# A change to a kernel

A Trainium2 kernel in raw Bass. Each change is traced through the code before it is run; then its result is given, and at the end why.

## The inputs

From the reference program:

~~~python
kernel_name = 'mk_adaln_d2_jaxref_r8_8990a8'
~~~

The reference program's inputs, by name, type and shape:

~~~text
L0_attn_hidden_states: float32 [4, 1024, 128]
L0_attn_Wq: float32 [128, 1024]
L0_attn_Wk: float32 [128, 256]
L0_attn_Wv: float32 [128, 256]
L0_attn_Wo: float32 [1024, 128]
L0_ffn_gate_w: float32 [8, 128]
L0_ffn_w1: float32 [8, 128, 352]
L0_ffn_w2: float32 [8, 176, 128]
L0_c: float32 [4, 128]
L0_wmod: float32 [128, 768]
L1_attn_W_in: float32 [128, 256]
L1_attn_conv_w: float32 [128, 1, 4]
L1_attn_conv_b: float32 [128]
L1_attn_W_xproj: float32 [128, 33]
L1_attn_log_A: float32 [128, 16]
L1_attn_D_param: float32 [128]
L1_attn_W_out: float32 [128, 128]
L1_ffn_router_w: float32 [128, 8]
L1_ffn_w1: float32 [8, 128, 512]
L1_ffn_w2: float32 [8, 512, 128]
L1_ffn_bias: float32 [1, 1, 128]
L1_c: float32 [4, 128]
L1_wmod: float32 [128, 768]
~~~

## The kernel

This version passes the check below. Parts that the changes do not touch are left out, as marked.

~~~python
from contextlib import ExitStack
import numpy as np
import concourse.bass as bass
from concourse import mybir
F32 = mybir.dt.float32
F32R = mybir.dt.float32r
BF16 = mybir.dt.bfloat16
ALU = mybir.AluOpType
ACT = mybir.ActivationFunctionType
AX = mybir.AxisListType.X
P = 128
BATCH, SEQ, HID = 4, 1024, 128
TOK = BATCH * SEQ
TILES = TOK // P
TPB = SEQ // P
BANK = 512
H, HKV, D = 16, 4, 64
E0, F0 = 8, 176
E1, F1 = 8, 512
NST = 16
TAPS = 4
CAPACITY = TOK // E1
THETA = 10000.0
EPS = 1e-5
NEG = -1e30
class Count:
    def __init__(self, sem):
        self.sem, self.value = sem, 0
class Queues:
    ENGINES = ("tensor", "vector", "scalar", "gpsimd", "sync")
    def __init__(self, nc, ctx):
        self.nc, self.ctx = nc, ctx
        self.todo = {e: [] for e in self.ENGINES}
        self.counts = {}
        self.met = {}
    def count(self, name):
        if name not in self.counts:
            self.counts[name] = Count(self.ctx.enter_context(self.nc.semaphore(name)))
        return self.counts[name]
    def put(self, engine, issue, wait=(), signal=None, step=1):
        todo = self.todo[engine]
        for name, value in wait:
            if self.met.get((engine, name), 0) < value:
                self.met[engine, name] = value
                todo.append((None, self.counts[name].sem, value))
        if signal is None:
            todo.append((issue, None, 0))
            return None
        count = self.count(signal)
        count.value += step
        todo.append((issue, count.sem, step))
        return signal, count.value
    def pe(self, issue, wait=(), signal=None):
        return self.put("tensor", issue, wait, signal)
    def dve(self, issue, wait=(), signal=None):
        return self.put("vector", issue, wait, signal)
    def act(self, issue, wait=(), signal=None):
        return self.put("scalar", issue, wait, signal)
    def pool(self, issue, wait=(), signal=None):
        return self.put("gpsimd", issue, wait, signal)
    def dma(self, out, in_, signal, wait=(), engine="sync"):
        if in_.dtype == F32R:
            out, in_ = out.bitcast(F32), in_.bitcast(F32)
        return self.put(engine, lambda e: e.dma_start(out, in_), wait, signal, 16)
    def run(self):
        todo, self.todo = self.todo, {e: [] for e in self.ENGINES}
        def emit(e, items):
            for issue, sem, n in items:
                if issue is None:
                    e.wait_ge(sem, n)
                elif sem is None:
                    issue(e)
                else:
                    issue(e).then_inc(sem, n)
        with self.nc.Block() as block:
            for name in self.ENGINES:
                if todo[name]:
                    def body(e, items=todo[name]):
                        emit(e, items)
                    {"tensor": block.tensor, "vector": block.vector, "scalar": block.scalar,
                     "gpsimd": block.gpsimd, "sync": block.sync}[name](body)
def modulation(q, nc, layer, c_t, wmod, mod_t, gate_bc):
    with ExitStack() as ctx:
        ct = ctx.enter_context(nc.sbuf_tensor(f"ct{layer}", [P, BATCH], F32))
        sct = ctx.enter_context(nc.sbuf_tensor(f"sct{layer}", [P, BATCH], F32))
        wm = ctx.enter_context(nc.sbuf_tensor(f"wm{layer}", [P, 6 * HID], F32))
        sign = ctx.enter_context(nc.sbuf_tensor(f"sign{layer}", [P, BATCH, HID], F32))
        size = ctx.enter_context(nc.sbuf_tensor(f"size{layer}", [P, BATCH, HID], F32))
        ps_col = ctx.enter_context(nc.psum_tensor(f"ps_col{layer}", [P, 6, BATCH], F32))
        ps_row = [ctx.enter_context(nc.psum_tensor(f"ps_row{layer}{w}", [P, BATCH, HID], F32)) for w in range(2)]
        in_c = q.dma(ct[:, :], c_t, "mod_in")
        in_w = q.dma(wm[:, :], wmod, "mod_in")
        got_c = q.act(lambda e: e.activation(sct[:, :], ct[:, :], ACT.Silu), [in_w], "mod_silu")
        for j in range(6):
            cols = q.pe(lambda e, j=j: e.matmul(ps_col[:, j, :], wm[:, j * HID:(j + 1) * HID], sct[:, :],
                                                start=True, stop=True), [got_c, in_w], "mod_pe")
        t = q.dve(lambda e: e.tensor_copy(mod_t[:, :, :], ps_col[:, :, :]), [cols], "mod_dve")
        for j in (1, 4):
            q.dve(lambda e, j=j: e.tensor_scalar(mod_t[:, j, :], ps_col[:, j, :], 1.0, None, ALU.add), [t], "mod_dve")
        for w, j in enumerate((2, 5)):
            for b in range(BATCH):
                rows = q.pe(lambda e, w=w, j=j, b=b: e.matmul(
                    ps_row[w][:, b, :], sct[:, b:b + 1].to_broadcast([P, P]), wm[:, j * HID:(j + 1) * HID],
                    start=True, stop=True), (), "mod_pe")
            t = q.dve(lambda e, w=w: e.tensor_scalar(sign[:, :, :], ps_row[w][:, :, :], 0.0, 2.0, ALU.is_ge, ALU.mult),
                      [rows, t], "mod_dve")
            t = q.dve(lambda e: e.tensor_scalar(sign[:, :, :], sign[:, :, :], -1.0, None, ALU.add), [t], "mod_dve")
            t = q.dve(lambda e, w=w: e.tensor_tensor(size[:, :, :], ps_row[w][:, :, :], sign[:, :, :], ALU.mult),
                      [t], "mod_dve")
            t = q.dve(lambda e, w=w: e.scalar_tensor_tensor(gate_bc[w][:, :, :], size[:, :, :], 0.25, sign[:, :, :],
                                                            ALU.max, ALU.mult), [t], "mod_dve")
        q.run()
def layernorm_t(q, nc, name, x, mod_t, shift, scale, h_t, ident, eps):
    with ExitStack() as ctx:
        stats = ctx.enter_context(nc.sbuf_tensor(f"stats{name}", [P, TILES, 6], F32))
        mv = ctx.enter_context(nc.sbuf_tensor(f"mv{name}", [P, TILES, 2], F32))
        std = ctx.enter_context(nc.sbuf_tensor(f"std{name}", [P, TILES], F32))
        rstd = ctx.enter_context(nc.sbuf_tensor(f"rstd{name}", [P, TILES], F32))
        nmr = ctx.enter_context(nc.sbuf_tensor(f"nmr{name}", [P, TILES], F32))
        xn = ctx.enter_context(nc.sbuf_tensor(f"xn{name}", [P, TILES, HID], F32))
        ps = [ctx.enter_context(nc.psum_tensor(f"ps_ln{name}{i}", [P, BANK], F32)) for i in range(4)]
        for i in range(TILES):
            t = q.dve(lambda e, i=i: e.bn_stats(stats[:, i, :], x[:, i, :]), (), "ln_stats")
        for i in range(TILES):
            t = q.dve(lambda e, i=i: e.bn_aggr(mv[:, i, :], stats[:, i, :]), [t], "ln_stats")
        t_std = q.act(lambda e: e.activation(std[:, :], mv[:, :, 1], ACT.Sqrt, bias=eps[:, 0:1]), [t], "ln_std")
        t = q.dve(lambda e: e.reciprocal(rstd[:, :], std[:, :]), [t_std], "ln_stats")
        t = q.dve(lambda e: e.scalar_tensor_tensor(nmr[:, :], mv[:, :, 0], -1.0, rstd[:, :], ALU.mult, ALU.mult),
                  [t], "ln_stats")
        free = [None] * 4
        for i in range(TILES):
            put = q.dve if i % 2 else q.pool
            t_n = put(lambda e, i=i: e.tensor_scalar(xn[:, i, :], x[:, i, :], rstd[:, i:i + 1], nmr[:, i:i + 1],
                                                     ALU.mult, ALU.add), [t], "ln_norm_dve" if i % 2 else "ln_norm_pool")
            n = i // 4
            w = [t_n] + ([free[n % 4]] if i % 4 == 0 and free[n % 4] else [])
            t_t = q.pe(lambda e, i=i, n=n: e.transpose(ps[n % 4][:, (i % 4) * P:(i % 4 + 1) * P], xn[:, i, :],
                                                       ident[:, :]), w, "ln_tr")
            if i % 4 == 3:
                b = i // TPB
                cols = slice(n * BANK, (n + 1) * BANK)
                if n % 2:
                    free[n % 4] = q.dve(lambda e, n=n, b=b, cols=cols: e.tensor_scalar(
                        h_t[:, cols], ps[n % 4][:, :], mod_t[:, scale, b:b + 1], mod_t[:, shift, b:b + 1],
                        ALU.mult, ALU.add), [t_t], "ln_out_dve")
                else:
                    free[n % 4] = q.act(lambda e, n=n, b=b, cols=cols: e.activation(
                        h_t[:, cols], ps[n % 4][:, :], ACT.Identity, bias=mod_t[:, shift, b:b + 1],
                        scale=mod_t[:, scale, b:b + 1]), [t_t], "ln_out_act")
        q.run()
def attention(q, nc, a, h_t, gate_bc, ident, ident_b):
    G = H // HKV
    NPAIR = G // 2
    NQB = SEQ // P
    NCH = SEQ // BANK
    x = h_t[:, :].rearrange("p (t n) -> p t n", n=HID)
    with ExitStack() as ctx:
        def sb(name, shape, dt=F32):
            return ctx.enter_context(nc.sbuf_tensor(name, shape, dt))
        def pb(name, shape):
            return ctx.enter_context(nc.psum_tensor(name, shape, F32))
# ... lines 162 to 210 left out
        state = {"at": 0, "m_free": [], "o_free": [], "v_done": {}}
        def take(n):
            if state["at"] + n > 4:
                state["at"] = 0
            i = state["at"]
            state["at"] = (i + n) % 4
            return range(i, i + n), ring[:, i * BANK:(i + n) * BANK], sum((ring_free[j] for j in range(i, i + n)), [])
        def release(banks, tokens):
            for j in banks:
                ring_free[j] = tokens
# ... lines 221 to 224 left out
        def project(g):
# ... lines 226 to 228 left out
            def begin_v():
# ... lines 230 to 238 left out
                state["v_done"][g] = t
            def begin(weights, c):
                n = state["rotations"] = state.get("rotations", -1) + 1
                i = n % 2
                banks, ps, free = take(1)
                cols = slice(b * SEQ + c * BANK, b * SEQ + (c + 1) * BANK)
                cc = slice(c * BANK, (c + 1) * BANK)
                t = q.pe(lambda e: e.matmul(ps, weights, h_t[:, cols], start=True, stop=True), [loaded] + free, "proj_pe")
                old = state.get(("split", i), [])
                q.dve(lambda e: e.tensor_tensor(rot[i][:, :], ps, cos[:, cc], ALU.mult), [t] + old, "rot_dve")
                t = q.dve(lambda e: e.stream_shuffle(other[i][:, :], ps, [k ^ 1 for k in range(32)]), (), "rot_dve")
                release(banks, [t])
                t = q.pool(lambda e: e.tensor_tensor(other[i][:, :], other[i][:, :], sin[:, cc], ALU.mult), [t], "rot_pool")
                t = q.pool(lambda e: e.tensor_tensor(rot[i][:, :], rot[i][:, :], other[i][:, :], ALU.add), [t], "rot_pool")
                return i, t
            def begin_k(c):
                begun.append((split_k, c, *begin(wk[:, kv, :, :], c)))
            def begin_q(pair, c):
                w0 = (kv * NPAIR + pair) * P
                begun.append((split_q(pair), c, *begin(wq[:, w0:w0 + P], c)))
# ... lines 259 to 272 left out
            def split_q(pair):
                def run(c, i, t):
                    cc = slice(c * BANK, (c + 1) * BANK)
                    hi = []
                    for odd in range(2):
                        lo = D if odd else 0
                        h = 2 * pair + odd
                        t_hi = q.dve(lambda e, lo=lo, h=h: e.tensor_copy(x1[buf][lo:lo + D, h, cc], rot[i][lo:lo + D, :]),
                                     [t] + x_free.get((g - 2, pair), []), "q_split")
                        hi.append(t_hi)
                        ready_x[g, h, c] = q.dma(x2[buf][lo:lo + D, h, cc], x1[buf][lo:lo + D, h, cc],
                                                 f"x2_q{buf}", [t_hi, consts] + x_free.get((g - 2, pair), []))
                    for odd in range(2):
                        lo, far = (D, 0) if odd else (0, D)
                        h = 2 * pair + odd
                        t = q.dve(lambda e, lo=lo, far=far, h=h: e.tensor_tensor(
                            x1[buf][far:far + D, h, cc], rot[i][lo:lo + D, :], x1[buf][lo:lo + D, h, cc].bitcast(F32),
                            ALU.subtract), [hi[odd]], "q_split")
                        ready_x[g, h] = [t]
                    state["split", i] = [t]
                return run
            def split():
                f, c, i, t = begun.pop(0)
                f(c, i, t)
            def both(f, *args):
                def run():
                    f(*args)
                    if len(begun) > 1:
                        split()
                return run
# ... lines 303 to 306 left out
        def first_pass(g):
# ... lines 308 to 310 left out
            def exp_of(i):
                banks, ps, n, col, t_m = waiting.pop(0)
                t_e = q.act(lambda e: e.activation(ps[:, 0:n], ps[:, 0:n], ACT.Exp, bias=neg_m[buf][:, col:col + 1],
                                                   accum_out=row_l[buf][:, col:col + 1]), [t_m], "s1_exp")
                release(banks, [t_e])
                state["last_exp"] = t_e
            def unit(h, qb):
                def run():
                    n = (qb + 1) * P
                    banks, ps, free = take(-(-n // BANK))
                    col = h * NQB + qb
                    qs = slice(qb * P, (qb + 1) * P)
                    first = True
                    for c0 in range(0, n, BANK):
                        c1 = min(c0 + BANK, n)
                        diag = c1 == n
                        q.pe(lambda e, c0=c0, c1=c1: e.matmul(ps[:, c0:c1], x1[buf][:, h, qs], k1[g % 3][:, c0:c1],
                                                              start=True, stop=False),
                             (ready_k[g] + ready_x[g, h] + free) if first else ())
                        q.pe(lambda e, c0=c0, c1=c1, diag=diag: e.matmul(
                            ps[:, c0:c1], x1[buf][:, h, qs], kl_dup[:, c0:c1], start=False, stop=not diag))
                        first = False
                    t = q.pe(lambda e: e.matmul(ps[:, n - P:n], ident_b[:, :], mask_b[:, 0, :], start=False, stop=True),
                             [t_mask], "s1_pe")
                    t_m = q.dve(lambda e: e.tensor_reduce(neg_m[buf][:, col:col + 1], ps[:, 0:n], AX, ALU.max, negate=True),
                                [t] + state.get(("lse_free", g - 2), []), "s1_max")
                    a_done[g] = [t]
                    waiting.append((banks, ps, n, col, t_m))
                    if len(waiting) > 1:
                        exp_of(0)
# ... lines 341 to 368 left out
        def second_pass(g):
# ... lines 370 to 380 left out
            def product():
                (pair, c, kb, off, _, last), t_p, n = pending.pop(0)
                w = BANK - off
                for odd in range(2):
                    wait = [t_p[odd]] + ([state["v_done"][g]] + state["o_free"] if kb == 0 else [])
                    t = q.pe(lambda e, odd=odd: e.matmul(
                        ps_o[odd * D:(odd + 1) * D, off:BANK], v[buf][:, kb, :],
# ... lines 388 to 395 left out
            def step(item):
                def run():
                    pair, c, kb, off, diag, last = item
                    w = BANK - off
                    q0 = c * BANK + off
                    n = state.setdefault("steps", 0)
                    state["steps"] += 1
                    tokens = []
                    for odd in range(2):
                        h = 2 * pair + odd
                        ks = slice(kb * P, (kb + 1) * P)
                        wait = state.get(("s_free", odd), []) + state["rows", buf] + [ready_x[g, G - 1, NCH - 1]]
                        q.pe(lambda e, odd=odd, h=h, ks=ks: e.matmul(
                            ps_s[odd][:, 0:w], k1[g % 3][:, ks], x1[buf][:, h, q0:q0 + w], start=True, stop=False), wait)
                        t = q.pe(lambda e, odd=odd, h=h, ks=ks: e.matmul(
                            ps_s[odd][:, 0:w], k2[g % 3][odd][:, ks], x2[buf][:, h, q0:q0 + w], start=False, stop=not diag),
                            (), None if diag else "s2_pe")
                        if diag:
                            t = q.pe(lambda e, odd=odd: e.matmul(ps_s[odd][:, 0:P], ident_b[:, :], mask_b[:, 1, :],
                                                                 start=False, stop=True), (), "s2_pe")
                        t = q.act(lambda e, odd=odd: e.activation(prob[2 * (n % 2) + odd][:, 0:w], ps_s[odd][:, 0:w],
                                                                  ACT.Exp), [t] + state.get(("prob", n % 2), []), "s2_exp")
                        state["s_free", odd] = [t]
                        tokens.append(t)
                    x_free[g, pair] = [("s2_pe", q.counts["s2_pe"].value)]
                    if pending:
                        product()
                    pending.append((item, tokens, n))
# ... lines 424 to 429 left out
        def output(b):
            x_in = q.dma(x[:, b * TPB:(b + 1) * TPB, :], a["x"][b].rearrange("(t p) n -> p t n", p=P), f"x_again{b % 2}",
                         [h_done[b]])
            for n in range(TPB // 4):
# ... lines 434 to 445 left out
                state["m_free"] = [t_s]
                state["res"] = [q.pool(lambda e, tile=tile: e.tensor_tensor(
                    x[:, tile:tile + 4, :], x[:, tile:tile + 4, :], scaled[:, :, :], ALU.add), [t_s, x_in], "wo_add")]
            state["wo_pe"] = [t]
        h_done = {}
        groups = BATCH * HKV
        order = []
        def spread(steps, start):
            total = sum(cost for cost, _ in steps)
            used = 0.0
            for cost, step in steps:
                order.append((start + used / total, step))
                used += cost
            return total
        for g in range(groups):
            def projected(g=g):
                h_done[g // HKV] = ("proj_pe", q.counts["proj_pe"].value)
            turn = project(g)
            before_pair_1 = sum(cost for cost, _ in turn[:2 * NCH])
            total = spread(turn + [(0.0, projected)] + first_pass(g), g)
            lag = before_pair_1 / total
            spread(second_pass(g), g + 1 + lag - 1e-6)
        for _, step in sorted(order, key=lambda item: item[0]):
            step()
        q.run()
def route(q, nc, name, ctx, h_t, gate, loaded, iota, tri, capacity):
    NE = 8
    shape = [P, TILES, NE]
    combine = ctx.enter_context(nc.sbuf_tensor(f"combine{name}", shape, F32))
    with ExitStack() as own:
        def sb(n, s=shape):
            return own.enter_context(nc.sbuf_tensor(f"{n}{name}", s, F32))
        ps = own.enter_context(nc.psum_tensor(f"ps_route{name}", shape, F32))
        prob, tmp, cand = sb("r_prob"), sb("r_tmp"), sb("r_cand")
        mask = [sb("r_mask0"), sb("r_mask1")]
        top = [sb("r_top0", [P, TILES]), sb("r_top1", [P, TILES])]
        red = sb("r_red", [P, TILES])
        for i in range(TILES):
            t = q.pe(lambda e, i=i: e.matmul(ps[:, i, :], h_t[:, i * P:(i + 1) * P], gate[:, :], start=True, stop=True),
                     [loaded], "route_pe")
        chain = [t]
        def dve(f):
            chain[0] = q.dve(f, [chain[0]], "route_dve")
        def over(v):
            return v[:, :].rearrange("p (t o) -> p t o", o=1).to_broadcast(shape)
        io = iota[:, :].rearrange("p (o n) -> p o n", o=1).to_broadcast(shape)
        dve(lambda e: e.tensor_reduce(red[:, :], ps[:, :, :], AX, ALU.max))
        dve(lambda e: e.tensor_tensor(tmp[:, :, :], ps[:, :, :], over(red), ALU.subtract))
        chain[0] = q.act(lambda e: e.activation(tmp[:, :, :], tmp[:, :, :], ACT.Exp), [chain[0]], "route_exp")
        dve(lambda e: e.tensor_reduce(red[:, :], tmp[:, :, :], AX, ALU.add))
        dve(lambda e: e.reciprocal(red[:, :], red[:, :]))
        dve(lambda e: e.tensor_tensor(prob[:, :, :], tmp[:, :, :], over(red), ALU.mult))
        dve(lambda e: e.tensor_copy(tmp[:, :, :], prob[:, :, :]))
        for k in range(2):
            m, tp = mask[k], top[k]
            dve(lambda e, tp=tp: e.tensor_reduce(tp[:, :], tmp[:, :, :], AX, ALU.max))
            dve(lambda e, tp=tp: e.tensor_tensor(cand[:, :, :], tmp[:, :, :], over(tp), ALU.is_equal))
            dve(lambda e: e.tensor_scalar(cand[:, :, :], cand[:, :, :], -float(NE), float(NE), ALU.mult, ALU.add))
            dve(lambda e: e.tensor_tensor(cand[:, :, :], cand[:, :, :], io, ALU.add))
            dve(lambda e: e.tensor_reduce(red[:, :], cand[:, :, :], AX, ALU.min))
            dve(lambda e, m=m: e.tensor_tensor(m[:, :, :], io, over(red), ALU.is_equal))
            if k == 0:
                dve(lambda e, m=m: e.scalar_tensor_tensor(tmp[:, :, :], m[:, :, :], -2.0, tmp[:, :, :], ALU.mult, ALU.add))
        if capacity is None:
            dve(lambda e: e.tensor_tensor(red[:, :], top[0][:, :], top[1][:, :], ALU.add))
            dve(lambda e: e.tensor_scalar(red[:, :], red[:, :], 1e-20, None, ALU.add))
            dve(lambda e: e.reciprocal(red[:, :], red[:, :]))
            for k in range(2):
                dve(lambda e, k=k: e.tensor_tensor(top[k][:, :], top[k][:, :], red[:, :], ALU.mult))
        else:
            ones = sb("r_ones", [P, P])
            t_one = q.pool(lambda e: e.memset(ones[:, :], 1.0), (), "route_pool")
            ps_rank = own.enter_context(nc.psum_tensor(f"ps_rank{name}", shape, F32))
            ps_tot = own.enter_context(nc.psum_tensor(f"ps_tot{name}", shape, F32))
            run_a, run_b = sb("r_run_a"), sb("r_run_b")
            for k in range(2):
                t = q.pe(lambda e, k=k: e.matmul(ps_rank[:, :, :], tri[:, :], mask[k][:, :, :], start=True, stop=True),
                         [chain[0], t_one], "rank_pe")
                chain[0] = q.pe(lambda e, k=k: e.matmul(ps_tot[:, :, :], ones[:, :], mask[k][:, :, :], start=True, stop=True),
                                (), "rank_pe")
                dve(lambda e: e.memset(run_a[:, 0:1, :], 0.0))
                dve(lambda e: e.tensor_copy(run_a[:, 1:TILES, :], ps_tot[:, 0:TILES - 1, :]))
                src, dst = run_a, run_b
                s = 1
                while s < TILES:
                    dve(lambda e, s=s, src=src, dst=dst: e.tensor_copy(dst[:, 0:s, :], src[:, 0:s, :]))
                    dve(lambda e, s=s, src=src, dst=dst: e.tensor_tensor(
                        dst[:, s:TILES, :], src[:, s:TILES, :], src[:, 0:TILES - s, :], ALU.add))
                    src, dst = dst, src
                    s *= 2
                dve(lambda e, src=src: e.tensor_tensor(src[:, :, :], src[:, :, :], ps_rank[:, :, :], ALU.add))
                dve(lambda e, src=src, k=k: e.scalar_tensor_tensor(mask[k][:, :, :], src[:, :, :], float(capacity),
                                                                   mask[k][:, :, :], ALU.is_lt, ALU.mult))
        dve(lambda e: e.tensor_tensor(tmp[:, :, :], mask[0][:, :, :], over(top[0]), ALU.mult))
        dve(lambda e: e.tensor_tensor(cand[:, :, :], mask[1][:, :, :], over(top[1]), ALU.mult))
        dve(lambda e: e.tensor_tensor(combine[:, :, :], tmp[:, :, :], cand[:, :, :], ALU.add))
        q.run()
    return combine
def experts(q, nc, name, x, h_t, combine, gate_bc, up, down, fp, gated, bias_bc):
    NE = 8
    NCHUNK = TOK // BANK
    NF = 2 if gated else 4
    with ExitStack() as ctx:
        def sb(n, s):
            return ctx.enter_context(nc.sbuf_tensor(f"{n}{name}", s, F32))
        hid = [sb(f"hid{i}", [fp, NF, BANK]) for i in range(2)]
        silu = [sb(f"silu{i}", [fp, BANK]) for i in range(2)]
        acc = [sb(f"acc{i}", [P, 4, HID]) for i in range(2)]
        part = [sb(f"part{i}", [P, 4, HID]) for i in range(2)]
        ps_up = [ctx.enter_context(nc.psum_tensor(f"ps_up{name}{i}", [P, 2, BANK], F32)) for i in range(3)]
        ps_dn = [ctx.enter_context(nc.psum_tensor(f"ps_dn{name}{i}", [P, 4, HID], F32)) for i in range(2)]
        up_free, dn_free = [[], [], []], [[], []]
        hid_free, part_free, silu_free = [[], []], [[], []], [[], []]
        acc_done = {}
        units = [(n, e) for n in range(NCHUNK) for e in range(NE)]
        made = {}
        def up_stage(k):
            n, e = units[k]
            cols = slice(n * BANK, (n + 1) * BANK)
            for j in range(2):
                r = (2 * k + j) % 3
# ... lines 567 to 584 left out
        def down_stage(k):
            n, e = units[k]
            ps = ps_dn[k % 2]
            for i in range(4):
                for f in range(NF):
                    t = q.pe(lambda en, i=i, f=f: en.matmul(ps[:, i, :], hid[k % 2][:, f, i * P:(i + 1) * P], down(e, f),
                                                            start=f == 0, stop=f == NF - 1),
                             [made[k]] + dn_free[k % 2] if i == 0 and f == 0 else (), "dn_pe" if i == 3 and f == NF - 1 else None)
            hid_free[k % 2] = [t]
            w = combine[:, 4 * n:4 * n + 4, e:e + 1].to_broadcast([P, 4, HID])
            a = acc[n % 2]
            if e == 0:
                t = q.dve(lambda en: en.tensor_tensor(a[:, :, :], ps[:, :, :], w, ALU.mult),
                          [t] + acc_done.get(n - 2, []), "dn_dve")
                dn_free[k % 2] = [t]
                acc_done[n] = [t]
                return
            pt = part[k % 2]
            t = q.dve(lambda en: en.tensor_tensor(pt[:, :, :], ps[:, :, :], w, ALU.mult), [t] + part_free[k % 2], "dn_dve")
            dn_free[k % 2] = [t]
            t = q.pool(lambda en: en.tensor_tensor(a[:, :, :], a[:, :, :], pt[:, :, :], ALU.add),
                       [t] + acc_done[n], "dn_add")
            part_free[k % 2] = [t]
            acc_done[n] = [t]
            if e == NE - 1:
                b = n * 4 // TPB
                if bias_bc is not None:
                    t = q.pool(lambda en: en.tensor_tensor(a[:, :, :], a[:, :, :],
                                                           bias_bc[:, :, :].to_broadcast([P, 4, HID]), ALU.add),
                               [t], "dn_add")
                t = q.pool(lambda en: en.tensor_tensor(a[:, :, :], a[:, :, :], gate_bc[:, b:b + 1, :].to_broadcast([P, 4, HID]),
                                                       ALU.mult), [t], "dn_add")
                t = q.pool(lambda en: en.tensor_tensor(x[:, 4 * n:4 * n + 4, :], x[:, 4 * n:4 * n + 4, :], a[:, :, :], ALU.add),
                           [t], "dn_add")
                acc_done[n] = [t]
        for k in range(len(units)):
            up_stage(k)
            if k:
                down_stage(k - 1)
        down_stage(len(units) - 1)
        q.run()
def selective_scan(q, nc, a, x, h_t, gate_bc):
    FG = P // NST
    NG = HID // FG
    with ExitStack() as ctx:
        def sb(n, s=(P, SEQ), dt=F32):
            return ctx.enter_context(nc.sbuf_tensor(f"m_{n}", list(s), dt))
        def pb(n, s):
            return ctx.enter_context(nc.psum_tensor(f"m_{n}", s, F32))
        w_in, w_x, w_out = sb("w_in", (P, 2 * HID)), sb("w_x", (P, 2 * NST + 1)), sb("w_out", (P, HID))
# ... lines 635 to 669 left out
        nw = [0]
        def product(lhs, cols, wait):
            i = nw[0] % 2
            nw[0] += 1
            return i, q.pe(lambda e, i=i: e.matmul(ps_w[i][:, :], lhs, cols, start=True, stop=True),
                           wait + w_free[i], "mw_pe")
# ... lines 676 to 726 left out
        def groups(b):
            k = b % 2
            pend = []
            def gather(g, r, t_hc):
                for c in range(SEQ // BANK):
                    w0 = P - FG - FG * g
                    t = q.pe(lambda e, c=c: e.matmul(ps_y[c][:, :], fold[:, w0:w0 + P], hc[r][:, c * BANK:(c + 1) * BANK],
                                                     start=g == 0, stop=g == NG - 1),
                             [t_hc] + (old.get(("ysum", b - 1), []) if g == 0 else []), "my_pe")
                old["hc", r] = [t]
                return t
# ... lines 738 to 771 left out
            for n in range(TPB // 4):
# ... lines 773 to 779 left out
                t_s = q.dve(lambda e, i=i: e.tensor_tensor(
                    scaled[:, :, :], ps_w[i][:, :].rearrange("p (j n) -> p j n", j=4),
                    gate_bc[:, b:b + 1, :].to_broadcast([P, 4, HID]), ALU.mult), [t_o] + old.get("res", []), "mo_dve")
                w_free[i] = [t_s]
                tile = b * TPB + n * 4
                old["res"] = [q.pool(lambda e, tile=tile: e.tensor_tensor(
                    x[:, tile:tile + 4, :], x[:, tile:tile + 4, :], scaled[:, :, :], ALU.add), [t_s], "mo_add")]
        for _ in prepare(0):
            pass
        for b in range(BATCH):
            ahead = prepare(b + 1) if b + 1 < BATCH else iter(())
            for _ in groups(b):
                next(ahead, None)
                next(ahead, None)
            for _ in ahead:
                pass
        q.run()
def program(nc, a, out):
    with ExitStack() as ctx:
        q = Queues(nc, ctx)
        def sb(name, shape, dt=F32):
            return ctx.enter_context(nc.sbuf_tensor(name, shape, dt))
        ident, ident_b = sb("ident", [P, P]), sb("ident_b", [P, P], BF16)
        eps = sb("eps", [P, 1])
        first_h = sb("first_h", [P, TOK])
        mod_t = [sb(f"mod_t{i}", [P, 6, BATCH]) for i in range(2)]
        gates = [[sb(f"gate0{w}", [P, BATCH, HID]) for w in range(2)]]
        q.dma(ident[:, :], a["ident"], "in0")
        with nc.sbuf_tensor("x_in", [P, TILES, HID], F32) as x_in:
          t = q.dma(x_in[:, :, :], a["x"].rearrange("b (t p) n -> p (b t) n", p=P), "in0")
          q.dve(lambda e: e.tensor_copy(ident_b[:, :], ident[:, :]), [t], "c0")
          q.dve(lambda e: e.memset(eps[:, :], EPS), (), "c0")
          modulation(q, nc, 0, a["c_t0"], a["wmod0"], mod_t[0], gates[0])
          layernorm_t(q, nc, "0", x_in, mod_t[0], 0, 1, first_h, ident, eps)
        attention(q, nc, a, first_h, gates[0][0], ident, ident_b)
        x = first_h[:, :].rearrange("p (t n) -> p t n", n=HID)
        h_t = sb("h_t", [P, TOK])
        gates.append([sb(f"gate1{w}", [P, BATCH, HID]) for w in range(2)])
        modulation(q, nc, 1, a["c_t1"], a["wmod1"], mod_t[1], gates[1])
        layernorm_t(q, nc, "1", x, mod_t[0], 3, 4, h_t, ident, eps)
        with ExitStack() as own:
            w1 = own.enter_context(nc.sbuf_tensor("w1_0", [P, E0, 4, F0 // 2], F32))
            w2 = own.enter_context(nc.sbuf_tensor("w2_0", [F0 // 2, E0, 2, HID], F32))
            gate = own.enter_context(nc.sbuf_tensor("gate_0", [P, E0], F32))
            iota = own.enter_context(nc.sbuf_tensor("iota_0", [P, E0], F32))
            q.dma(gate[:, :], a["gate_w"], "in1")
            t = q.dma(iota[:, :], a["iota"], "in1")
            src = a["w1_0"].rearrange("e h (s c f) -> h e c s f", s=2, c=2)
            for e_ in range(E0):
                for c in range(2):
                    t = q.dma(w1[:, e_, 2 * c:2 * c + 2, :], src[:, e_, c, :, :], "in1")
            t = q.dma(w2[:, :, :, :], a["w2_0"].rearrange("e (c f) n -> f e c n", c=2), "in1")
            combine = route(q, nc, "0", own, h_t, gate, t, iota, None, None)
            experts(q, nc, "0", x, h_t, combine, gates[0][1], lambda e, j: w1[:, e, j, :], lambda e, f: w2[:, e, f, :],
                    F0 // 2, True, None)
        layernorm_t(q, nc, "2", x, mod_t[1], 0, 1, h_t, ident, eps)
        selective_scan(q, nc, a, x, h_t, gates[1][0])
        layernorm_t(q, nc, "3", x, mod_t[1], 3, 4, h_t, ident, eps)
        with ExitStack() as own:
            w1 = own.enter_context(nc.sbuf_tensor("w1_1", [P, E1, F1], F32))
            w2 = own.enter_context(nc.sbuf_tensor("w2_1", [P, E1, F1 // P, HID], F32))
            gate = own.enter_context(nc.sbuf_tensor("gate_1", [P, E1], F32))
            iota = own.enter_context(nc.sbuf_tensor("iota_1", [P, E1], F32))
            tri = own.enter_context(nc.sbuf_tensor("tri", [P, P], F32))
            bias = own.enter_context(nc.sbuf_tensor("bias", [P, 1, HID], F32))
            q.dma(gate[:, :], a["router_w"], "in2")
            q.dma(iota[:, :], a["iota"], "in2")
            q.dma(tri[:, :], a["tri"], "in2")
            q.dma(bias[:, :, :], a["bias"].to_broadcast([P, 1, HID]), "in2")
            q.dma(w1[:, :, :], a["w1_1"].rearrange("e h f -> h e f"), "in2")
            t = q.dma(w2[:, :, :, :], a["w2_1"].rearrange("e (c f) n -> f e c n", f=P), "in2")
            combine = route(q, nc, "1", own, h_t, gate, t, iota, tri, CAPACITY)
            experts(q, nc, "1", x, h_t, combine, gates[1][1], lambda e, j: w1[:, e, j * P:(j + 1) * P],
                    lambda e, f: w2[:, e, f, :], P, False, bias)
        t = q.dma(out.rearrange("b (t p) n -> p (b t) n", p=P), x[:, :, :], "out")
        q.put("sync", lambda e: e.nop(), [t])
        q.run()
def constants():
    inv = (1.0 / THETA ** (np.arange(0, D, 2, dtype=np.float32) / np.float32(D))).astype(np.float32)
    freqs = np.arange(SEQ, dtype=np.float32)[:, None] * inv[None, :]
    emb = np.concatenate([freqs, freqs], axis=-1)[:, 0::2].astype(np.float32)
    cos, sin = np.cos(emb).T, np.sin(emb).T
    cos = np.repeat(cos, 2, axis=0)
    sin = np.repeat(sin, 2, axis=0) * np.tile(np.array([-1.0, 1.0], np.float32), D // 2)[:, None]
    i = np.arange(P)
    later = (i[None, :] > i[:, None]).astype(np.float32)
    fg = P // NST
    j = np.arange(HID // fg * P)
    w = np.arange(2 * P - fg)
    return {
        "cos": np.tile(cos, (2, 1)).astype(np.float32),
        "sin": np.tile(sin, (2, 1)).astype(np.float32),
        "masks": np.stack([later * np.float32(NEG), later.T * np.float32(NEG)], axis=1).astype(np.float32),
        "ident": np.eye(P, dtype=np.float32),
        "tri": later,
        "iota": np.tile(np.arange(E0, dtype=np.float32), (P, 1)),
        "sel": (i[:, None] == j[None, :] // NST).astype(np.float32),
        "fold": (w[None, :] == P - fg + i[:, None] // NST).astype(np.float32),
    }
def kernel(**inputs):
    import concourse.bacc as bacc
    from concourse.bass_utils import run_bass_kernel_spmd
    arr = {k: np.asarray(v) for k, v in inputs.items()}
# ... lines 883 to 898 left out
    for name, value in fields.items():
        value = np.ascontiguousarray(value)
        arrays[f"in_{name}"] = value
        aps[name] = nc.dram_tensor(f"in_{name}", value.shape, mybir.dt.from_np(value.dtype), kind="ExternalInput").ap()
    out = nc.dram_tensor("out_x", (BATCH, SEQ, HID), F32, kind="ExternalOutput").ap()
# ... lines 904 to 907 left out
~~~

## The check

Each version is built for the chip and then run in the instruction-level simulator with its race detector on. The run must end, and the outputs must be finite and agree with the reference within bounds. A version can fail by a data race, a semaphore race, a deadlock, NaN or inf, wrong values, a read of memory that it has not written, or a refusal by the build. The simulator fills memory that was never written with NaN and refuses most reads of bytes that still belong to an earlier tile.

## Change 1, to the kernel above

~~~diff
--- before.py
+++ after.py
@@ -4,6 +4,7 @@
 from concourse import mybir
 F32 = mybir.dt.float32
 F32R = mybir.dt.float32r
+I32 = mybir.dt.int32
 BF16 = mybir.dt.bfloat16
 ALU = mybir.AluOpType
 ACT = mybir.ActivationFunctionType
@@ -79,7 +80,7 @@
                         emit(e, items)
                     {"tensor": block.tensor, "vector": block.vector, "scalar": block.scalar,
                      "gpsimd": block.gpsimd, "sync": block.sync}[name](body)
-def modulation(q, nc, layer, c_t, wmod, mod_t, gate_bc):
+def modulation(q, nc, layer, c_t, wmod, mod_t, gate_bc, rows_bc=None):
     with ExitStack() as ctx:
         ct = ctx.enter_context(nc.sbuf_tensor(f"ct{layer}", [P, BATCH], F32))
         sct = ctx.enter_context(nc.sbuf_tensor(f"sct{layer}", [P, BATCH], F32))
@@ -109,15 +110,23 @@
                       [t], "mod_dve")
             t = q.dve(lambda e, w=w: e.scalar_tensor_tensor(gate_bc[w][:, :, :], size[:, :, :], 0.25, sign[:, :, :],
                                                             ALU.max, ALU.mult), [t], "mod_dve")
+        if rows_bc is not None:
+            for w, j in enumerate((3, 4)):
+                for b in range(BATCH):
+                    rows = q.pe(lambda e, w=w, j=j, b=b: e.matmul(
+                        ps_row[w][:, b, :], sct[:, b:b + 1].to_broadcast([P, P]), wm[:, j * HID:(j + 1) * HID],
+                        start=True, stop=True), [t], "mod_pe")
+                q.dve(lambda e, w=w: e.tensor_scalar(rows_bc[w][:, :, :], ps_row[w][:, :, :], float(w), None, ALU.add),
+                      [rows], "mod_dve")
         q.run()
-def layernorm_t(q, nc, name, x, mod_t, shift, scale, h_t, ident, eps):
+def layernorm_t(q, nc, name, x, mod_t, shift, scale, h_t, ident, eps, rows_bc=None, h=None):
     with ExitStack() as ctx:
         stats = ctx.enter_context(nc.sbuf_tensor(f"stats{name}", [P, TILES, 6], F32))
         mv = ctx.enter_context(nc.sbuf_tensor(f"mv{name}", [P, TILES, 2], F32))
         std = ctx.enter_context(nc.sbuf_tensor(f"std{name}", [P, TILES], F32))
         rstd = ctx.enter_context(nc.sbuf_tensor(f"rstd{name}", [P, TILES], F32))
         nmr = ctx.enter_context(nc.sbuf_tensor(f"nmr{name}", [P, TILES], F32))
-        xn = ctx.enter_context(nc.sbuf_tensor(f"xn{name}", [P, TILES, HID], F32))
+        xn = h if h is not None else ctx.enter_context(nc.sbuf_tensor(f"xn{name}", [P, TILES, HID], F32))
         ps = [ctx.enter_context(nc.psum_tensor(f"ps_ln{name}{i}", [P, BANK], F32)) for i in range(4)]
         for i in range(TILES):
             t = q.dve(lambda e, i=i: e.bn_stats(stats[:, i, :], x[:, i, :]), (), "ln_stats")
@@ -133,13 +142,20 @@
             t_n = put(lambda e, i=i: e.tensor_scalar(xn[:, i, :], x[:, i, :], rstd[:, i:i + 1], nmr[:, i:i + 1],
                                                      ALU.mult, ALU.add), [t], "ln_norm_dve" if i % 2 else "ln_norm_pool")
             n = i // 4
+            if rows_bc is not None:
+                for op, r in ((ALU.mult, 1), (ALU.add, 0)):
+                    t_n = put(lambda e, i=i, op=op, r=r: e.tensor_tensor(xn[:, i, :], xn[:, i, :], rows_bc[r][:, i // TPB, :], op),
+                              [t_n], "ln_norm_dve" if i % 2 else "ln_norm_pool")
             w = [t_n] + ([free[n % 4]] if i % 4 == 0 and free[n % 4] else [])
             t_t = q.pe(lambda e, i=i, n=n: e.transpose(ps[n % 4][:, (i % 4) * P:(i % 4 + 1) * P], xn[:, i, :],
                                                        ident[:, :]), w, "ln_tr")
             if i % 4 == 3:
                 b = i // TPB
                 cols = slice(n * BANK, (n + 1) * BANK)
-                if n % 2:
+                if rows_bc is not None:
+                    free[n % 4] = q.act(lambda e, n=n, cols=cols: e.activation(h_t[:, cols], ps[n % 4][:, :], ACT.Copy),
+                                        [t_t], "ln_out_act")
+                elif n % 2:
                     free[n % 4] = q.dve(lambda e, n=n, b=b, cols=cols: e.tensor_scalar(
                         h_t[:, cols], ps[n % 4][:, :], mod_t[:, scale, b:b + 1], mod_t[:, shift, b:b + 1],
                         ALU.mult, ALU.add), [t_t], "ln_out_dve")
@@ -471,7 +487,11 @@
 def route(q, nc, name, ctx, h_t, gate, loaded, iota, tri, capacity):
     NE = 8
     shape = [P, TILES, NE]
-    combine = ctx.enter_context(nc.sbuf_tensor(f"combine{name}", shape, F32))
+    if capacity is None:
+        combine = ctx.enter_context(nc.sbuf_tensor(f"combine{name}", shape, F32))
+    else:
+        slot = ctx.enter_context(nc.sbuf_tensor("slot", [P, 2, TILES], I32))
+        weight = ctx.enter_context(nc.sbuf_tensor("weight", [P, 2, TILES], F32))
     with ExitStack() as own:
         def sb(n, s=shape):
             return own.enter_context(nc.sbuf_tensor(f"{n}{name}", s, F32))
@@ -534,8 +554,16 @@
                     src, dst = dst, src
                     s *= 2
                 dve(lambda e, src=src: e.tensor_tensor(src[:, :, :], src[:, :, :], ps_rank[:, :, :], ALU.add))
-                dve(lambda e, src=src, k=k: e.scalar_tensor_tensor(mask[k][:, :, :], src[:, :, :], float(capacity),
-                                                                   mask[k][:, :, :], ALU.is_lt, ALU.mult))
+                late = 2.0 * NE * capacity
+                dve(lambda e, src=src: e.tensor_scalar(tmp[:, :, :], src[:, :, :], float(capacity), late, ALU.is_ge, ALU.mult))
+                dve(lambda e, src=src: e.tensor_tensor(tmp[:, :, :], tmp[:, :, :], src[:, :, :], ALU.add))
+                dve(lambda e: e.scalar_tensor_tensor(tmp[:, :, :], io, float(capacity), tmp[:, :, :], ALU.mult, ALU.add))
+                dve(lambda e, k=k: e.tensor_tensor(tmp[:, :, :], tmp[:, :, :], mask[k][:, :, :], ALU.mult))
+                dve(lambda e: e.tensor_reduce(red[:, :], tmp[:, :, :], AX, ALU.add))
+                dve(lambda e, k=k: e.tensor_copy(slot[:, k, :], red[:, :]))
+                dve(lambda e, k=k: e.tensor_copy(weight[:, k, :], top[k][:, :]))
+            q.run()
+            return slot, weight
         dve(lambda e: e.tensor_tensor(tmp[:, :, :], mask[0][:, :, :], over(top[0]), ALU.mult))
         dve(lambda e: e.tensor_tensor(cand[:, :, :], mask[1][:, :, :], over(top[1]), ALU.mult))
         dve(lambda e: e.tensor_tensor(combine[:, :, :], tmp[:, :, :], cand[:, :, :], ALU.add))
@@ -622,6 +650,116 @@
             if k:
                 down_stage(k - 1)
         down_stage(len(units) - 1)
+        q.run()
+def capacity_experts(q, nc, x, h, slot, weight, w1_in, w2, bias_bc, gate_bc, ident, slots_in, slots_out, out):
+    NE, NF = E1, F1 // P
+    NSLOT = NE * CAPACITY
+    SB = CAPACITY // P
+    with ExitStack() as ctx:
+        def sb(n, s, dt=F32):
+            return ctx.enter_context(nc.sbuf_tensor(f"c_{n}", s, dt))
+        got = sb("got", [P, 2, TILES, HID])
+        w_stage = [sb(f"w_stage{i}", [P, F1]) for i in range(2)]
+        w_hi, w_lo = ([sb(f"{n}{i}", [P, F1], F32R) for i in range(2)] for n in ("w_hi", "w_lo"))
+        rows = [sb(f"rows{i}", [P, SB, HID]) for i in range(2)]
+        xt_hi, xt_lo = ([sb(f"{n}{i}", [P, CAPACITY], F32R) for i in range(2)] for n in ("xt_hi", "xt_lo"))
+        hid = [sb(f"hid{i}", [P, NF, CAPACITY]) for i in range(2)]
+        res = [sb(f"res{i}", [P, SB, HID]) for i in range(2)]
+        acc = [sb(f"acc{i}", [P, 4, HID]) for i in range(2)]
+        ps_up = [ctx.enter_context(nc.psum_tensor(f"c_up{i}", [P, 2, BANK], F32)) for i in range(2)]
+        ps_tr = [ctx.enter_context(nc.psum_tensor(f"c_tr{i}", [P, BANK], F32)) for i in range(2)]
+        ps_dn = [ctx.enter_context(nc.psum_tensor(f"c_dn{i}", [P, SB, HID], F32)) for i in range(2)]
+        def scatter(k):
+            for i in range(TILES):
+                t = q.put("gpsimd", lambda e, i=i, k=k: e.indirect_dma_start(
+                    slots_in[k][:, :], bass.IndirectOffsetOnAxis(ap=slot[:, k, i:i + 1], axis=0), h[:, i, :], None,
+                    bounds_check=NSLOT - 1, oob_is_err=False), (), f"scatter{k}", 16)
+            return t
+        def gather(k, written):
+            for i in range(TILES):
+                q.put("gpsimd", lambda e, i=i, k=k: e.indirect_dma_start(
+                    got[:, k, i, :], None, slots_out[k][:, :], bass.IndirectOffsetOnAxis(ap=slot[:, k, i:i + 1], axis=0),
+                    bounds_check=NSLOT - 1, oob_is_err=False), written + [zeroed], f"gather{k}_{i // 4}", 16)
+        zeroed = q.dve(lambda e: e.memset(got[:, :, :, :], 0.0), (), "got_zero")
+        scattered = [scatter(0), scatter(1)]
+        free = {}
+        made = {}
+        def begin(n):
+            k, e_, i = n // NE, n % NE, n % 2
+            t_w = q.dma(w_stage[i][:, :], w1_in[e_], f"c_w{i}", free.get(("stage", i), []))
+            t_h = q.dve(lambda e: e.tensor_copy(w_hi[i][:, :], w_stage[i][:, :]), [t_w] + free.get(("up", i), []), "c_wsplit")
+            t_w = q.dve(lambda e: e.tensor_tensor(w_lo[i][:, :], w_stage[i][:, :], w_hi[i][:, :].bitcast(F32), ALU.subtract),
+                        [t_h], "c_wsplit")
+            free["stage", i] = [t_w]
+            t = q.dma(rows[i][:, :, :], slots_in[k][e_ * CAPACITY:(e_ + 1) * CAPACITY, :].rearrange("(s p) n -> p s n", p=P),
+                      f"c_rows{i}", [scattered[k]] + free.get(("rows", i), []))
+            for j in range(SB):
+                t_t = q.pe(lambda e, j=j: e.transpose(ps_tr[i][:, j * P:(j + 1) * P], rows[i][:, j, :], ident[:, :]),
+                           [t] + free.get(("tr", i), []) if j == 0 else (), "c_tr" if j == SB - 1 else None)
+            free["rows", i] = [t_t]
+            t = q.dve(lambda e: e.tensor_copy(xt_hi[i][:, :], ps_tr[i][:, :]), [t_t] + free.get(("up", i), []), "c_xsplit")
+            t = q.dve(lambda e: e.tensor_tensor(xt_lo[i][:, :], ps_tr[i][:, :], xt_hi[i][:, :].bitcast(F32), ALU.subtract),
+                      [t], "c_xsplit")
+            free["tr", i] = [t]
+            for j in range(NF // 2):
+                for m in range(2):
+                    f = slice((2 * j + m) * P, (2 * j + m + 1) * P)
+                    parts = ((w_hi, xt_hi), (w_hi, xt_lo), (w_lo, xt_hi))
+                    for p, (w, xx) in enumerate(parts):
+                        t_u = q.pe(lambda e, j=j, m=m, f=f, w=w, xx=xx, p=p: e.matmul(
+                            ps_up[j][:, m, :], w[i][:, f], xx[i][:, :], start=p == 0, stop=p == 2),
+                            [t, t_w] + free.get(("ps", j), []) if m == 0 and p == 0 else (),
+                            "c_up" if m == 1 and p == 2 else None)
+                t_g = q.act(lambda e, j=j: e.activation(hid[i][:, 2 * j:2 * j + 2, :], ps_up[j][:, :, :], ACT.Gelu_apprx_tanh),
+                            [t_u] + free.get(("hid", i), []), "c_gelu")
+                free["ps", j] = [t_g]
+            free["up", i] = [t_u]
+            made[n] = t_g
+        def end(n):
+            e_, i = n % NE, n % 2
+            for j in range(SB):
+                for f in range(NF):
+                    t = q.pe(lambda e, j=j, f=f: e.matmul(ps_dn[i][:, j, :], hid[i][:, f, j * P:(j + 1) * P], w2[:, e_, f, :],
+                                                          start=f == 0, stop=f == NF - 1),
+                             [made[n]] + free.get(("dn", i), []) if j == 0 and f == 0 else (),
+                             "c_dn" if j == SB - 1 and f == NF - 1 else None)
+            free["hid", i] = [t]
+            t = q.act(lambda e: e.activation(res[i][:, :, :], ps_dn[i][:, :, :], ACT.Copy), [t] + free.get(("res", i), []), "c_res")
+            free["dn", i] = [t]
+            t = q.dma(slots_out[n // NE][e_ * CAPACITY:(e_ + 1) * CAPACITY, :].rearrange("(s p) n -> p s n", p=P), res[i][:, :, :],
+                      f"c_out{i}", [t])
+            free["res", i] = [t]
+        def results(k):
+            return free["res", 0] + free["res", 1]
+        for n in range(2 * NE):
+            begin(n)
+            if n:
+                end(n - 1)
+            if n == NE:
+                gather(0, results(0))
+        end(2 * NE - 1)
+        state = {}
+        gather(1, results(1))
+        def wide(v):
+            return v.rearrange("p (t o) -> p t o", o=1).to_broadcast([P, 4, HID])
+        def mix(m):
+            ts = slice(4 * m, 4 * m + 4)
+            a, b = acc[m % 2], m * 4 // TPB
+            t = q.dve(lambda e: e.tensor_tensor(a[:, :, :], got[:, 0, ts, :], wide(weight[:, 0, ts]), ALU.mult),
+                      [(f"gather0_{m}", 4 * 16)] + state.get(m % 2, []), "c_mix")
+            t_1 = q.dve(lambda e: e.tensor_tensor(got[:, 1, ts, :], got[:, 1, ts, :], wide(weight[:, 1, ts]), ALU.mult),
+                        [(f"gather1_{m}", 4 * 16)], "c_mix")
+            t = q.dve(lambda e: e.tensor_tensor(a[:, :, :], a[:, :, :], bias_bc[:, :, :].to_broadcast([P, 4, HID]), ALU.add),
+                      [t], "c_mix")
+            t = q.dve(lambda e: e.tensor_tensor(a[:, :, :], a[:, :, :], got[:, 1, ts, :], ALU.add), [t, t_1], "c_mix")
+            t = q.dve(lambda e: e.tensor_tensor(a[:, :, :], a[:, :, :], gate_bc[:, b:b + 1, :].to_broadcast([P, 4, HID]), ALU.mult),
+                      [t], "c_mix")
+            t = q.dve(lambda e: e.tensor_tensor(x[:, ts, :], x[:, ts, :], a[:, :, :], ALU.add), [t], "c_mix")
+            state[m % 2] = [t]
+            q.dma(out[b, (m * 4 % TPB) * P:(m * 4 % TPB + 4) * P, :].rearrange("(t p) n -> p t n", p=P), x[:, ts, :], "out", [t])
+        for m in range(TILES // 4):
+            mix(m)
+        q.put("sync", lambda e: e.nop(), [("out", q.counts["out"].value)])
         q.run()
 def selective_scan(q, nc, a, x, h_t, gate_bc):
     FG = P // NST
@@ -804,18 +942,27 @@
         first_h = sb("first_h", [P, TOK])
         mod_t = [sb(f"mod_t{i}", [P, 6, BATCH]) for i in range(2)]
         gates = [[sb(f"gate0{w}", [P, BATCH, HID]) for w in range(2)]]
+        slots_in, slots_out = ([nc.dram_tensor(f"{n}{k}", (E1 * CAPACITY, HID), F32, kind="Internal").ap()
+                                for k in range(2)] for n in ("slots_in", "slots_out"))
+        zeros = sb("zeros", [P, 1, HID])
+        t_zero = q.pool(lambda e: e.memset(zeros[:, :, :], 0.0), (), "zeros")
         q.dma(ident[:, :], a["ident"], "in0")
         with nc.sbuf_tensor("x_in", [P, TILES, HID], F32) as x_in:
           t = q.dma(x_in[:, :, :], a["x"].rearrange("b (t p) n -> p (b t) n", p=P), "in0")
           q.dve(lambda e: e.tensor_copy(ident_b[:, :], ident[:, :]), [t], "c0")
           q.dve(lambda e: e.memset(eps[:, :], EPS), (), "c0")
           modulation(q, nc, 0, a["c_t0"], a["wmod0"], mod_t[0], gates[0])
+          for k in range(2):
+              t_zero = q.dma(slots_in[k].rearrange("(s p) n -> p s n", p=P), zeros[:, :, :].to_broadcast([P, E1 * CAPACITY // P, HID]),
+                             "slots_zero", [t_zero])
           layernorm_t(q, nc, "0", x_in, mod_t[0], 0, 1, first_h, ident, eps)
+        q.put("sync", lambda e: e.nop(), [t_zero])
         attention(q, nc, a, first_h, gates[0][0], ident, ident_b)
         x = first_h[:, :].rearrange("p (t n) -> p t n", n=HID)
         h_t = sb("h_t", [P, TOK])
         gates.append([sb(f"gate1{w}", [P, BATCH, HID]) for w in range(2)])
-        modulation(q, nc, 1, a["c_t1"], a["wmod1"], mod_t[1], gates[1])
+        rows_bc = [sb(f"rows_bc{w}", [P, BATCH, HID]) for w in range(2)]
+        modulation(q, nc, 1, a["c_t1"], a["wmod1"], mod_t[1], gates[1], rows_bc)
         layernorm_t(q, nc, "1", x, mod_t[0], 3, 4, h_t, ident, eps)
         with ExitStack() as own:
             w1 = own.enter_context(nc.sbuf_tensor("w1_0", [P, E0, 4, F0 // 2], F32))
@@ -834,9 +981,8 @@
                     F0 // 2, True, None)
         layernorm_t(q, nc, "2", x, mod_t[1], 0, 1, h_t, ident, eps)
         selective_scan(q, nc, a, x, h_t, gates[1][0])
-        layernorm_t(q, nc, "3", x, mod_t[1], 3, 4, h_t, ident, eps)
         with ExitStack() as own:
-            w1 = own.enter_context(nc.sbuf_tensor("w1_1", [P, E1, F1], F32))
+            h = own.enter_context(nc.sbuf_tensor("h_nat", [P, TILES, HID], F32))
             w2 = own.enter_context(nc.sbuf_tensor("w2_1", [P, E1, F1 // P, HID], F32))
             gate = own.enter_context(nc.sbuf_tensor("gate_1", [P, E1], F32))
             iota = own.enter_context(nc.sbuf_tensor("iota_1", [P, E1], F32))
@@ -846,14 +992,10 @@
             q.dma(iota[:, :], a["iota"], "in2")
             q.dma(tri[:, :], a["tri"], "in2")
             q.dma(bias[:, :, :], a["bias"].to_broadcast([P, 1, HID]), "in2")
-            q.dma(w1[:, :, :], a["w1_1"].rearrange("e h f -> h e f"), "in2")
             t = q.dma(w2[:, :, :, :], a["w2_1"].rearrange("e (c f) n -> f e c n", f=P), "in2")
-            combine = route(q, nc, "1", own, h_t, gate, t, iota, tri, CAPACITY)
-            experts(q, nc, "1", x, h_t, combine, gates[1][1], lambda e, j: w1[:, e, j * P:(j + 1) * P],
-                    lambda e, f: w2[:, e, f, :], P, False, bias)
-        t = q.dma(out.rearrange("b (t p) n -> p (b t) n", p=P), x[:, :, :], "out")
-        q.put("sync", lambda e: e.nop(), [t])
-        q.run()
+            layernorm_t(q, nc, "3", x, mod_t[1], 3, 4, h_t, ident, eps, rows_bc, h)
+            slot, weight = route(q, nc, "1", own, h_t, gate, t, iota, tri, CAPACITY)
+            capacity_experts(q, nc, x, h, slot, weight, a["w1_1"], w2, bias, gates[1][1], ident, slots_in, slots_out, out)
 def constants():
     inv = (1.0 / THETA ** (np.arange(0, D, 2, dtype=np.float32) / np.float32(D))).astype(np.float32)
     freqs = np.arange(SEQ, dtype=np.float32)[:, None] * inv[None, :]
~~~

### Trace

1. The hunks in diff order.
- `modulation` gains `rows_bc`: eight matmuls into `ps_row[w]` and two DVE writes.
- `layernorm_t` gains `rows_bc` and `h`; `xn` may be `h`, with two extra ops per tile and ACT copies into `h_t`.
- `route` with a capacity builds `slot` (int32) and `weight`, and returns early.
- `capacity_experts` is new: semaphores `scatter*`, `gather*_*`, `c_*`, `got_zero`, and 8 PSUM banks.
- `program` adds DRAM `slots_in`/`slots_out`, `zeros`, `rows_bc` and `h_nat`; it drops `w1_1` and the single final store.

2. Modulation rows. The first matmul into `ps_row[0]` waits `[t]`, the last DVE gate write, which follows every read of both `ps_row` tensors. `rows` is the fourth matmul and is waited on by DVE. For w=0, j=3 gives shift + 0. For w=1, j=4 gives scale + 1. `sct[:, b:b+1]` broadcast makes every output partition equal to the row, so `rows_bc[1]` multiplies and `rows_bc[0]` adds, matching `mod_t[1], 3, 4`.

3. Layernorm "3". Tile 0 runs on Pool: normalise, then multiply by `rows_bc[1][:, 0, :]` waiting `[t_n]`, then add `rows_bc[0]` waiting again. Each wait between dependent Pool instructions is present. Tile 1 does the same on DVE, and tile 31 uses batch 31//8 = 3. All operands are in SBUF, so Pool is legal. The transpose waits the last `t_n`. Tile 16 is n=4, bank 0, and waits `free[0]`, the ACT copy of n=0. No bank is rewritten early.

4. Moved loads. The `in2` DMAs are now issued before layernorm "3". Are all their readers ordered? `t` is the last count of `in2`; `route` has PE wait it before the first matmul, and the DVE chain starts from the last matmul. `iota` and `tri` follow, and `bias` and `w2` are read in a later block. The removed `w1` load has no remaining reader.

5. Slot arithmetic. CAPACITY is 4096/8 = 512 and `late` is 2*8*512 = 8192. `tmp` becomes rank + 512*e, plus 8192 if rank ≥ 512. The mask multiply leaves one entry and the sum extracts it. Kept slots are 512*e + rank, at most 4095; dropped ones are at least 8192. All are exact in fp32 and as int32. `src` ranks come from the same `tri`/`ones` products, and the mask is still unclipped when read. Tokens per k get distinct slots. `weight` copies `top[k]`, as the old unnormalised product did. The chain serialises everything, and k=1 matmuls wait the last DVE copy.

6. Zeroing of `slots_in`. `zeros` is written by Pool with signal `zeros`=1, and the first DMA waits on it. The second DMA waits `slots_zero`≥16. The sync nop in the attention block waits 32. Scatters are several blocks later. Unfilled slots therefore hold 0, not NaN. Each DMA has 4096 runs of 512 B; over 16 engines that is 256 each, far below 65,535.

7. Scatter. 32 indirect DMAs per k go from Pool, each reading `h[:, i, :]` and `slot[:, k, i:i+1]`, both finished in earlier blocks. The Trainium skill (DMA: Bandwidth & Descriptors) warns that repeated destination indices lose data and that DMAs are not ordered. Could two scatters hit one row? Step 5 gives unique valid rows and `bounds_check=NSLOT - 1` drops the rest; k=0 and k=1 have separate DRAM. The reader waits `scattered[k]` = 32*16 = 512, every increment. The pair is disjoint by address, although only by data.

8. `begin(0)`, `begin(1)`, `begin(2)`. n=2 reuses slot 0: the stage DMA waits `free["stage",0]`, which is the subtract of n=0. `w_hi` and `xt_hi` wait `free["up",0]`, the last up matmul of n=0. `w_lo` and `xt_lo` follow them on DVE under explicit waits. `rows[0]` waits the transposes of n=0. `ps_tr[0]` waits `free["tr",0]`, the second DVE read. Each of `c_w0` and `c_rows0` has one DMA in flight at a time, since the chain back to the next issue passes through its own completion.

9. Up products. For each j, two banks and three F32R matmuls per bank, with `start=p == 0`. PE waits `[t, t_w]` plus the GELU of n-1 on `ps_up[j]`. Both operands are F32R, written as F32R by DVE; only one PSUM input occurs in the `xt_lo` subtract. Banks: `ps_up` 4, `ps_tr` 2, `ps_dn` 2, total 8. Other PSUM tensors are closed by then.

10. `end(n)`. Down matmuls wait `made[n]`, the last GELU, and `free["dn",i]`. Four groups share one bank but run one after another, so a later start clears bits only of finished groups. `hid` is rewritten after `free["hid",i]`. `res` is rewritten by ACT after `free["res",i]`, the store of n-2, so `c_out0` stores are serial too.

11. Gather 0 is queued at n=8 after `end(7)`. `results(0)` is then `c_out0`≥64 (n=0,2,4,6) and `c_out1`≥64 (n=1,3,5,7). Could the n=8 store help reach 64 early? Its ACT producer waits 64 first, which closes it. Gather 1 waits 128 on each. Both wait `zeroed`, so dropped tokens keep 0 in `got`.

12. Deadlock. Sync order is w0, rows0, w1, rows1, out0, w2, rows2, out1. rows0 needs scatters, which need nothing in the block. out0 needs PE work on n=0, issued after `begin(1)`, whose inputs are already queued. Pool blocks in gather 0 only after both scatters. No cycle appears at n=8 or n=15 either.

13. Mix. m=0 waits `gather0_0`≥64 and `gather1_0`≥64, each exactly four DMAs. The in-place multiply of `got[:, 1, ...]` feeds `t_1`, which the add waits for. m=7 gives b=3, rows 512..1023, tiles 28..31. The output DMA waits the final add, and sync waits `out` = 8*16 = 128.

14. Space. Expert phase: `got` 32768, stages 4096, `w_hi`/`w_lo` 8192, `rows` 4096, `xt` 8192, `hid` 16384, `res` 4096, `acc` 4096, total 81920 B. With about 34 KiB in `own` and 46 KiB persistent, this is well under 208 KiB. Attention grows by 512 B and the scan by 4608 B; their totals sit in lines left out and cannot be formed.

15. Naming. The semaphore `zeros` shares its text with the SBUF tensor `zeros`, and `c_rows0` likewise. The Trainium skill does not say how names are compared, and no printed line treats them as one table, so the verdict does not rest on this.

16. Weighing. No fault is established. The riskiest access is the set of unordered indirect writes into `slots_in[k]`, closed by unique `slot` values with the bounds check and by the wait of `[scattered[k]]`. Residual risk lies in unseen space totals and conservative tracking of indirect accesses. The forecast is a pass.

Verdict before the run: it passes the check (chance of passing: 77 in 100).

### Result

The version passed the check.

## Why change 1 passed

A near version failed with a semaphore race:

~~~text
SemaphoreRace: DVE (I-19324) waits for semaphore $194 gather0 >= 16, which can be met by Pool (I-19753) (incremented it to 16) and also by Pool (I-19825) (incremented it to 64): on hardware the wait may pass after either.
~~~

From that version to this one:

~~~diff
--- before.py
+++ after.py
@@ -678,8 +678,7 @@
         def gather(k, written):
             for i in range(TILES):
-                n = k * TILES + i
-                yield i, q.put("gpsimd", lambda e, i=i, k=k: e.indirect_dma_start(
+                q.put("gpsimd", lambda e, i=i, k=k: e.indirect_dma_start(
                     got[:, k, i, :], None, slots_out[k][:, :], bass.IndirectOffsetOnAxis(ap=slot[:, k, i:i + 1], axis=0),
-                    bounds_check=NSLOT - 1, oob_is_err=False), written + [zeroed], f"gather{n % 8}", 16)
+                    bounds_check=NSLOT - 1, oob_is_err=False), written + [zeroed], f"gather{k}_{i // 4}", 16)
         zeroed = q.dve(lambda e: e.memset(got[:, :, :, :], 0.0), (), "got_zero")
         scattered = [scatter(0), scatter(1)]
@@ -738,10 +737,8 @@
                 end(n - 1)
             if n == NE:
-                for _ in gather(0, results(0)):
-                    pass
+                gather(0, results(0))
         end(2 * NE - 1)
         state = {}
-        tokens = dict(gather(1, results(1)))
-        first = {i: (f"gather{i % 8}", 16 * (i // 8 + 1)) for i in range(TILES)}
+        gather(1, results(1))
         def wide(v):
             return v.rearrange("p (t o) -> p t o", o=1).to_broadcast([P, 4, HID])
@@ -750,7 +747,7 @@
             a, b = acc[m % 2], m * 4 // TPB
             t = q.dve(lambda e: e.tensor_tensor(a[:, :, :], got[:, 0, ts, :], wide(weight[:, 0, ts]), ALU.mult),
-                      [first[i] for i in range(4 * m, 4 * m + 4)] + state.get(m % 2, []), "c_mix")
+                      [(f"gather0_{m}", 4 * 16)] + state.get(m % 2, []), "c_mix")
             t_1 = q.dve(lambda e: e.tensor_tensor(got[:, 1, ts, :], got[:, 1, ts, :], wide(weight[:, 1, ts]), ALU.mult),
-                        [tokens[i] for i in range(4 * m, 4 * m + 4)], "c_mix")
+                        [(f"gather1_{m}", 4 * 16)], "c_mix")
             t = q.dve(lambda e: e.tensor_tensor(a[:, :, :], a[:, :, :], bias_bc[:, :, :].to_broadcast([P, 4, HID]), ALU.add),
                       [t], "c_mix")
~~~

The easiest break is the first read of gathered rows in `mix`. Pool queues 32 indirect DMAs for each `k`, and within a `k` nothing makes a later one wait for an earlier one.

The near version named semaphores `f"gather{n % 8}"`. With `n = k * TILES + i`, tiles 0, 8, 16 and 24 of `k=0` all raise `gather0`, to 16, 32, 48 and 64. `first[0]` waited for 16. The message says that wait can be met by I-19753 (to 16) and by I-19825 (to 64), likely tiles 0 and 24. So `got[:, 0, 0, :]` could be read while tile 0 is in flight.

Here `f"gather{k}_{i // 4}"` gives each semaphore exactly four DMAs, those of one `mix(m)`. The waits `(f"gather0_{m}", 4 * 16)` and `(f"gather1_{m}", 4 * 16)` ask for 64, the sum of every increment, so no subset can meet them. DMAs may still finish in any order.

The rule comes from the message and from the Trainium skill (DMA: Bandwidth & Descriptors): with several DMAs in flight on one semaphore, a later one's engine completions can fill an intermediate count. The total is safe because each DMA adds only 16. The scatters follow it too: the `rows` load waits for 32 * 16 = 512 on `scatter{k}`. The chip is not run.

The trace in hindsight. The forecast was right. Step 13 decided it: `gather0_0` and `gather1_0` reach 64 with "each exactly four DMAs", so the wait is for the total. It did not spell out that an intermediate value would be unsafe, which is the near version's fault. Steps 7, 8, 10 and 11 closed other shared DMA semaphores: 512 for a scatter, one load in flight on `c_w0` and `c_rows0`, serial stores, then 64 and 128 before the gathers.

The expert-phase sum recounts to 81920 B. The attention and scan totals in step 14 rested on left-out lines. The result settles for this build that space suffices and that the shared names of step 15 are accepted, and for this simulator that the indirect scatters are not reported as racing.

To carry over. When several unordered DMAs share a semaphore, list every DMA that raises it and compare their sum with each wait. A wait below the sum of the increments that may be in flight can pass before the tile it is meant for has landed, unless each increment that it leaves out is ordered after the wait or after the increments that it counts.
